# A change to a kernel

A Trainium2 kernel in Tile for eight cores. Each change is traced through the code before it is run; then its result is given, and at the end why.

## The inputs

From the reference program:

~~~python
kernel_name = 'mk_decoder_preln_d1_seqx_r8_05e152'
~~~

The reference program's inputs, by name, type and shape, before any split over the cores:

~~~text
x: bfloat16 [32, 128, 128]
ctx_1024: bfloat16 [32, 128, 128]
L0_attn_w_qkv: bfloat16 [384, 128]
L0_attn_w_out: bfloat16 [128, 128]
L0_xattn_Wq: bfloat16 [128, 128]
L0_xattn_bq: bfloat16 [128]
L0_xattn_Wk: bfloat16 [128, 128]
L0_xattn_bk: bfloat16 [128]
L0_xattn_Wv: bfloat16 [128, 128]
L0_xattn_bv: bfloat16 [128]
L0_xattn_Wo: bfloat16 [128, 128]
L0_xattn_bo: bfloat16 [128]
L0_ffn_gate_w: bfloat16 [128, 8]
L0_ffn_w1: bfloat16 [8, 128, 512]
L0_ffn_w2: bfloat16 [8, 512, 128]
~~~

## The kernel

This version passes the check below.

~~~python
import contextlib
import numpy as np
import ml_dtypes
import concourse.bass as bass
from concourse import mybir
F32 = mybir.dt.float32
BF = mybir.dt.bfloat16
I32 = mybir.dt.int32
U32 = mybir.dt.uint32
AF = mybir.ActivationFunctionType
ALU = mybir.AluOpType
AX = mybir.AxisListType
ET = mybir.EngineType
NEG = -1.0e30
SCALE = float(1.0 / np.sqrt(8.0))
EPS = 1e-5
REC_LO, REC_HI = 1.0e-25, 1.0e25
def input_shard_spec():
    s = (("core_a", "core_b", "hbm"), None, None)
    return {"x": s, "ctx_1024": s}
def _constants():
    i = np.arange(128)
    ident = np.eye(128, dtype=np.float32)
    j = np.arange(128)
    perm = np.zeros((128, 128), np.float32)
    perm[8 * (j // 8) + (j % 8 + 4) % 8, j] = 1.0
    qq = np.arange(32)[:, None]
    ko = np.arange(64)[None, :]
    d = qq + 32 - ko
    self_gen = np.where((d >= 0) & (d < 32), 0.0, NEG)
    self_first = np.where((d >= 0) & (d < 32) & (ko >= 32), 0.0, NEG)
    w = 15 - d
    cross_gen = np.where((w >= 0) & (w < 16), 0.0, NEG)
    cross_first = np.where((w >= 0) & (w < 16) & (w <= qq), 0.0, NEG)
    def rows(m, r0=0):
        z = np.zeros((128, m.shape[1]), np.float32)
        z[r0:r0 + m.shape[0]] = m
        return z
    mk = [np.tile(np.concatenate([first, gen, gen, gen], axis=1), (4, 1))
          for gen, first in ((self_gen, self_first), (cross_gen, cross_first))]
    e32r = np.tile(np.eye(32), (4, 1))
    vmask = ((i % 32) // 8)[:, None] == np.arange(4)[None, :]
    vm = np.repeat(vmask[:, :, None], 128, axis=2).astype(np.float32).reshape(128, 512)
    ow = np.zeros((128, 160), np.float32)
    ow[:, 32:] = 1.0
    cba = [ident, perm, mk[0], e32r, vm, mk[1], ow]
    inv = 1.0 / 10000.0 ** (np.arange(0, 8, 2, dtype=np.float64) / 8)
    ang = np.arange(128)[None, :] * inv[(i % 4)][:, None]
    sgn = np.where(i % 8 < 4, -1.0, 1.0)[:, None]
    t, j = np.arange(128)[:, None], np.arange(32)[None, :]
    m_self = np.where(j >= 31 - t, 0.0, NEG)
    m_cross = np.where(j[:, :16] <= t, 0.0, NEG)
    iota = np.tile(np.arange(8, dtype=np.float64), (128, 1))
    cf = np.concatenate([np.cos(ang), np.sin(ang) * sgn, iota, m_self, m_cross], axis=1).astype(np.float32)
    bf = ml_dtypes.bfloat16
    return np.concatenate(cba, axis=1).astype(bf), cf
def kernel(tc, ins, outs):
    nc = tc.nc
    cba_np, cf_np = _constants()
    cba_d = nc.inline_tensor(cba_np.view(np.uint8), name="cba").bitcast(BF)
    cf_d = nc.inline_tensor(cf_np, name="cf")
    V, S, T, G = nc.vector, nc.scalar, nc.tensor, nc.gpsimd
    with tc.sbuf_pool(name="sb", bufs=1) as sb, tc.sbuf_pool(name="wk", bufs=3) as wk, \
            tc.sbuf_pool(name="fb", bufs=1) as fb, tc.tile_pool(name="dr", bufs=1, space=bass.MemoryType.DRAM) as dr, \
            tc.psum_pool(name="pX", bufs=1) as pX, tc.psum_pool(name="pS", bufs=2) as pS, \
            tc.psum_pool(name="pM", bufs=3) as pM:
        x = sb.tile([128, 2, 2, 128], BF, name="x")
        wn = sb.tile([128, 8, 128], BF, name="wn")
        cba = sb.tile([128, cba_np.shape[1]], BF, name="cbat")
        cf = sb.tile([128, 312], F32, name="cft")
        ctx = sb.tile([128, 2, 2, 128], BF, name="ctx")
        def load_tokens(eng, t, p, src):
            eng.dma_start(out=t[:, p].rearrange("m q c -> m (q c)"),
                          in_=src[2 * p:2 * p + 2].flatten().rearrange("(m f) -> m f", f=256))
        load_tokens(nc.sync, x, 0, ins["x"])
        load_tokens(nc.sync, x, 1, ins["x"])
        nc.scalar.dma_start(out=wn[:, 0:3, :], in_=ins["L0_attn_w_qkv"].rearrange("(g p) c -> p g c", p=128))
        nc.sync.dma_start(out=cba[:, 0:544], in_=cba_d[:, 0:544])
        nc.sync.dma_start(out=cf[:], in_=cf_d[:, :])
        nc.scalar.dma_start(out=cba[:, 544:], in_=cba_d[:, 544:])
        for p in range(2):
            load_tokens(nc.sync, ctx, p, ins["ctx_1024"])
        for k, nm in enumerate(["L0_attn_w_out", "L0_xattn_Wq", "L0_xattn_Wk", "L0_xattn_Wv", "L0_xattn_Wo"]):
            nc.sync.dma_start(out=wn[:, 3 + k, :], in_=ins[nm][:, :])
        bqk = sb.tile([128, 2], BF, name="bqk")
        nc.sync.dma_start(out=bqk[:, 0:1], in_=ins["L0_xattn_bq"].rearrange("(c o) -> c o", o=1))
        nc.sync.dma_start(out=bqk[:, 1:2], in_=ins["L0_xattn_bk"].rearrange("(c o) -> c o", o=1))
        bvo = sb.tile([128, 4, 128], BF, name="bvo")
        V.memset(bvo[:], 0.0)
        nc.sync.dma_start(out=bvo[0:1, 0, :], in_=ins["L0_xattn_bv"].rearrange("(o c) -> o c", o=1))
        nc.sync.dma_start(out=bvo[0:1, 1, :], in_=ins["L0_xattn_bo"].rearrange("(o c) -> o c", o=1))
        nc.sync.dma_start(out=bvo[0:1, 2, :], in_=ins["L0_xattn_bq"].rearrange("(o c) -> o c", o=1))
        nc.sync.dma_start(out=bvo[0:1, 3, :], in_=ins["L0_xattn_bk"].rearrange("(o c) -> o c", o=1))
        gw = sb.tile([128, 8], BF, name="gw")
        nc.sync.dma_start(out=gw[:], in_=ins["L0_ffn_gate_w"][:, :])
        w1 = sb.tile([128, 8, 512], BF, name="w1")
        w2 = sb.tile([128, 8, 512], BF, name="w2")
        for e0 in range(0, 8, 2):
            nc.sync.dma_start(out=w1[:, e0:e0 + 2, :], in_=ins["L0_ffn_w1"][e0:e0 + 2].rearrange("e c f -> c e f"))
            nc.sync.dma_start(out=w2[:, e0:e0 + 2, :].rearrange("p e (k c) -> p e k c", k=4),
                              in_=ins["L0_ffn_w2"][e0:e0 + 2].rearrange("e (p k) c -> p e k c", k=4))
        def splitter(t):
            o = [0]
            def take(n):
                a = t[:, o[0]:o[0] + n]
                o[0] += n
                return a
            return take
        take = splitter(cba)
        ident, perm = take(128), take(128)
        mk_self = take(256)
        e32 = take(32)
        vm = take(512).rearrange("p (v t) -> p v t", v=4)
        mk_cross = take(256)
        ow = take(160)
        cosT, sinT, iota = cf[:, 0:128], cf[:, 128:256], cf[:, 256:264]
        masks = {32: cf[:, 264:296], 16: cf[:, 296:312]}
        base_e = sb.tile([128, 512], F32, name="base_e")
        mhalf = sb.tile([128, 2], F32, name="mhalf")
        G.memset(mhalf[:], -0.5)
        G.memset(base_e[:], float(np.e))
        bqkf = sb.tile([128, 2], F32, name="bqkf")
        wT = sb.tile([128, 10, 128], BF, name="wT")
        xnT = sb.tile([128, 4, 160], BF, name="xnT")
        xnTs = sb.tile([128, 4, 160], BF, name="xnTs")
        ctxT = sb.tile([128, 4, 160], BF, name="ctxT")
        QKs = sb.tile([128, 4, 2, 160], BF, name="QKs")
        Ks = QKs[:, :, 1, :]
        Kc = sb.tile([128, 4, 160], BF, name="Kc")
        zf = sb.tile([128, 512], BF, name="zf")
        V.memset(zf[:], 0.0)
        for t in (xnTs, QKs[:, :, 1, :], ctxT, Kc):
            V.memset(t[:, :, 0:32], 0.0)
        dep = mybir.DependencyInfo(mybir.DependencyClass.NoSync, mybir.DependencyReason.DATA)
        rstd = [None]
        def behind_rstd(i):
            tc.add_manual_dep(i.ins, rstd[0].ins.name, dep, reason='Pool order')
        Vflat = [sb.tile([128, 2304], BF, name=n) for n in ("Vws", "Vwc")]
        Vws, Vwc = (t[:].rearrange("p (c h a d) -> p c h a d", c=8, h=16, a=2) for t in Vflat)
        def window_consts(k, eng):
            t = (Vws, Vwc)[k]
            i = eng.memset(Vflat[k][:].bitcast(F32), 0.0)
            if eng is G:
                behind_rstd(i)
        window_consts(0, V)
        def window_ones(k):
            t = (Vws, Vwc)[k]
            for a in range(2):
                behind_rstd(G.memset(t[64 * a:64 * a + 64, :, :, a, 8:9], 1.0))
        xfT = sb.tile([128, 2, 256], BF, name="xfT")
        cw = sb.tile([128, 4, 8], F32, name="cw")
        gate_tiles = [(sb.tile([128, 2], F32, name="t%d" % p), sb.tile([128, 2, 2, 8], F32, name="eq%d" % p))
                      for p in range(2)]
        xo = sb.tile([128, 2, 256], BF, name="xo")
        acc = sb.tile([128, 2, 2, 128], F32, name="acc")
        every = sb.tile([128, 2, 8, 256], BF, name="every")
        recs = sb.tile([128, 4, 16, 2], F32, name="recs")
        bad = sb.tile([128, 4, 32], BF, name="bad")
        scr = dr.tile([8, 160, 256], BF, name="scr")
        xres = pX.tile([128, 2, 2, 128], F32, name="xres")
        def wt(shape, dtype, name, bufs=None):
            return wk.tile(shape, dtype, name=name) if bufs is None else wk.tile(shape, dtype, name=name, bufs=bufs)
        def st():
            return pS.tile([128, 2, 512], F32, name="S", tag="S")
        def mt():
            return pM.tile([128, 512], F32, name="m", tag="m")
        def mtb():
            return pM.tile([128, 1024], BF, name="mb", tag="m")
        last_exp = [None]
        def evac(eng, out, in_):
            if eng is S:
                S.copy(out=out, in_=in_)
            else:
                V.tensor_copy(out=out, in_=in_)
        def norm_T(src, eng, out):
            s6 = wt([128, 2, 6], F32, name="s6")
            mv = wt([128, 2, 2], F32, name="mv")
            rs = wt([128, 2], F32, name="rs")
            xn = wt([128, 2, 128], BF, name="xn")
            for q in range(2):
                V.bn_stats(out=s6[:, q, :], in_=src[:, q, :])
            for q in range(2):
                V.bn_aggr(out=mv[:, q, :], in_=s6[:, q, :])
            V.tensor_scalar(out=rs[:], in0=mv[:, :, 1], scalar1=EPS, scalar2=None, op0=ALU.add)
            rstd[0] = G.tensor_tensor(out=rs[:], in0=rs[:], in1=mhalf[:], op=ALU.pow)
            yield
            for q in range(2):
                V.tensor_scalar(out=xn[:, q, :], in0=src[:, q, :], scalar1=mv[:, q, 0:1], scalar2=rs[:, q:q + 1],
                                op0=ALU.subtract, op1=ALU.mult)
            px = mtb()
            for q in range(2):
                T.transpose(px[:, 128 * q:128 * q + 128], xn[:, q, :], ident)
            evac(eng, out, px[:, 0:256] if len(out.shape) == 2 else
                 px[:, 0:256].rearrange("c (q b t) -> c b t q", q=2, b=2))
        def by_time(t, p):
            return t[:, 2 * p:2 * p + 2, 32:160].rearrange("c b (t q) -> c b t q", q=2)
        def s_tile(mk, g):
            S2 = st()
            S2v = S2[:].rearrange("p j (b c x) -> p j c b x", b=2, c=2)
            for c in range(2):
                for j in range(2):
                    R = slice(64 * g + 32 * j, 64 * g + 32 * j + 32)
                    T.matmul(S2v[:, j, c].rearrange("p b (v q) -> p b v q", v=4), lhsT=mk[R, 128 * c:128 * c + 128],
                             rhs=e32[R].unsqueeze(1).unsqueeze(1).to_broadcast([32, 2, 4, 32]),
                             start=(c == 0), stop=False, skip_group_check=True)
            return S2
        def project(p, OT, wo, bias):
            OTv = OT[:].rearrange("d (m q) -> d q m", q=2)
            for q in range(2):
                if bias is not None:
                    T.matmul(xres[:, p, q, :], lhsT=ow[:, 32:160], rhs=bias, start=False, stop=False, skip_group_check=True)
                T.matmul(xres[:, p, q, :], lhsT=OTv[:, q, :], rhs=wo, start=False, stop=True, skip_group_check=True)
        def guard(kind):
            r = recs[:, kind].rearrange("p h a -> p (h a)")
            low = wt([128, 32], BF, name="low")
            V.tensor_scalar(out=low[:], in0=r, scalar1=REC_LO, scalar2=None, op0=ALU.is_lt)
            V.scalar_tensor_tensor(out=bad[:, kind, :], in0=r, scalar=REC_HI, in1=low[:], op0=ALU.is_gt, op1=ALU.max)
        def attention(p, Q, K, Vw, mk, kind, wo, bias, evac_eng):
            P = wt([128, 4, 2, 2, 4, 32], BF, name="P", bufs=2)
            Ss = [s_tile(mk, g) for g in range(2)]
            for bb in range(2):
                for g in range(2):
                    S2 = Ss[g]
                    S2v = S2[:].rearrange("p j (b c v q) -> p j b c v q", b=2, c=2, v=4)
                    for qb in range(4):
                        for j in range(2):
                            R = slice(64 * g + 32 * j, 64 * g + 32 * j + 32)
                            a, c = qb // 2, qb % 2
                            T.matmul(S2v[64 * a:64 * a + 64, j, bb, c], lhsT=K[R, 2 * p + bb, 32 * qb:32 * qb + 64],
                                     rhs=Q[R, bb, :, 32 * qb:32 * qb + 32], start=False, stop=True,
                                     skip_group_check=True)
                for g in range(2):
                    last_exp[0] = S.activation(
                        out=P[:, 2 * g:2 * g + 2, bb].rearrange("p j c v q -> p j (c v q)"),
                        in_=Ss[g][:, :, 256 * bb:256 * bb + 256], func=AF.Exp, scale=SCALE)
            yield
            On = wt([128, 2, 128], BF, name="On")
            Om = mt()
            O = Om[:, 0:288].rearrange("p (h a d) -> p h a d", a=2, d=9)
            for h in range(16):
                r, v = h // 4, h % 4
                for bb in range(2):
                    for c in range(2):
                        j = 2 * bb + c
                        T.matmul(O[32 * j:32 * j + 32, h], lhsT=P[:, r, bb, c, v, :], rhs=Vw[:, 4 * p + j, h],
                                 start=True, stop=True, skip_group_check=True)
            rec = recs[:, kind]
            V.reciprocal(out=rec, in_=O[:, :, :, 8])
            if kind == 3:
                guard(kind)
            V.tensor_tensor(out=On[:].rearrange("p a (h d) -> p h a d", d=8), in0=O[:, :, :, 0:8],
                            in1=rec.unsqueeze(3).to_broadcast([128, 16, 2, 8]), op=ALU.mult)
            if kind != 3:
                guard(kind)
            yield "on%d" % kind
            ps = mtb()
            for a in range(2):
                T.transpose(ps[:, 128 * a:128 * a + 128], On[:, a, :], ident)
            OT = wt([128, 256], BF, name="OT")
            evac(evac_eng, OT[:].rearrange("p (b a x) -> p a b x", b=2, a=2), ps[:, 0:256].rearrange("p (a b x) -> p a b x", a=2, b=2))
            project(p, OT, wo, bias)
            yield
        def vwin(p, src, w, bias, Vw):
            pv = mt()
            for bb in range(2):
                for c in range(2):
                    o = pv[:, (2 * bb + c) * 128:(2 * bb + c) * 128 + 128]
                    T.matmul(o, lhsT=src[:, 2 * p + bb, 32 * c:32 * c + 128], rhs=w,
                             start=True, stop=bias is None, skip_group_check=True)
                    if bias is not None:
                        T.matmul(o, lhsT=ow[:, 32 * c:32 * c + 128], rhs=bias, start=False, stop=True, skip_group_check=True)
            for a in range(2):
                S.copy(out=Vw[64 * a:64 * a + 64, 4 * p:4 * p + 4, :, a, 0:8],
                       in_=pv[64 * a:64 * a + 64].rearrange("p (c h d) -> p c h d", c=4, d=8))
        def init_xres():
            T.matmul(xres[:].rearrange("m p q c -> m (p q c)"), lhsT=ident, rhs=x[:].rearrange("m p q c -> m (p q c)"),
                     start=True, stop=False, skip_group_check=True)
        def mask_q(Q, bb, qr):
            V.tensor_tensor(out=Q[:, bb], in0=vm, in1=qr.unsqueeze(1).to_broadcast([128, 4, 128]), op=ALU.mult)
        def self_attn(p):
            yield from norm_T(x[:, p], S, by_time(xnTs, p))
            yield
            pq = st()
            B = slice(2 * p, 2 * p + 2)
            for j, k in enumerate((0, 1, 2, 3)):
                T.matmul(pq[:, j // 2, (j % 2) * 256:(j % 2) * 256 + 256], lhsT=wT[:, k, :], rhs=xnTs[:, B, 32:160],
                         start=True, stop=True)
            yield
            Q = wt([128, 2, 4, 128], BF, name="Q", bufs=2)
            for bb in range(2):
                t1 = wt([128, 2, 128], BF, name="t1")
                t2 = wt([128, 2, 128], BF, name="t2")
                for j, (t, cs) in enumerate(((t1, cosT), (t2, sinT))):
                    V.tensor_tensor(out=t[:], in0=pq[:, j, :].rearrange("p (k b t) -> p b k t", k=2, b=2)[:, bb],
                                    in1=cs.unsqueeze(1).to_broadcast([128, 2, 128]), op=ALU.mult)
                V.tensor_tensor(out=QKs[:, 2 * p + bb, :, 32:160], in0=t1[:], in1=t2[:], op=ALU.add)
                mask_q(Q, bb, QKs[:, 2 * p + bb, 0, 32:160])
            vwin(p, xnTs, wT[:, 4, :], None, Vws)
            yield
            yield from attention(p, Q, Ks, Vws, mk_self, p, wT[:, 5, :], None, S)
        def cross_attn(p, evac_eng):
            yield from norm_T(xres[:, p], evac_eng, by_time(xnT, p))
            yield
            pq = mt()
            B = slice(2 * p, 2 * p + 2)
            T.matmul(pq[:, 0:256], lhsT=wT[:, 6, :], rhs=xnT[:, B, 32:160], start=True, stop=True)
            yield
            qr = wt([128, 2, 128], BF, name="qr")
            S.activation(out=qr[:], in_=pq[:, 0:256].rearrange("p (b t) -> p b t", b=2), func=AF.Identity,
                         bias=bqkf[:, 0:1], scale=1.0)
            Q = wt([128, 2, 4, 128], BF, name="Q", bufs=2)
            for bb in range(2):
                mask_q(Q, bb, qr[:, bb, :])
            yield
            yield from attention(p, Q, Kc, Vwc, mk_cross, 2 + p, wT[:, 9, :], bvo[:, 1, :], evac_eng)
        def gate_top2(p):
            pg = mt()
            t, eq = gate_tiles[p]
            m8 = wt([128, 2, 8], F32, name="m8")
            ix = wt([128, 2, 8], U32, name="ix")
            df = wt([128, 2], F32, name="df")
            for q in range(2):
                T.matmul(pg[:, q * 8:q * 8 + 8], lhsT=xfT[:, p, q * 128:q * 128 + 128], rhs=gw[:], start=True, stop=True)
            for q in range(2):
                V.max(out=m8[:, q, :], in_=pg[:, q * 8:q * 8 + 8])
            V.tensor_tensor(out=df[:], in0=m8[:, :, 1], in1=m8[:, :, 0], op=ALU.subtract)
            for q in range(2):
                V.max_index(out=ix[:, q, :], in_max=m8[:, q, :], in_values=pg[:, q * 8:q * 8 + 8])
            V.tensor_tensor(out=eq[:], in0=iota.unsqueeze(1).unsqueeze(1).to_broadcast([128, 2, 2, 8]),
                            in1=ix[:, :, 0:2].unsqueeze(3).to_broadcast([128, 2, 2, 8]), op=ALU.is_equal)
            G.tensor_tensor(out=t[:], in0=base_e[:, 0:2], in1=df[:], op=ALU.pow)
        def gate_weights(p):
            t, eq = gate_tiles[p]
            s1 = wt([128, 2], F32, name="s1")
            c12 = wt([128, 2, 2], F32, name="c12")
            u = wt([128, 2, 2, 8], F32, name="u")
            V.tensor_scalar(out=s1[:], in0=t[:], scalar1=1.0, scalar2=None, op0=ALU.add)
            V.reciprocal(out=c12[:, :, 0], in_=s1[:])
            V.tensor_tensor(out=c12[:, :, 1], in0=t[:], in1=c12[:, :, 0], op=ALU.mult)
            V.tensor_tensor(out=u[:], in0=eq[:], in1=c12[:].unsqueeze(3).to_broadcast([128, 2, 2, 8]), op=ALU.mult)
            V.tensor_tensor(out=cw[:, 2 * p:2 * p + 2, :], in0=u[:, :, 0], in1=u[:, :, 1], op=ALU.add)
        def ffn_in(p, eng):
            yield from norm_T(xres[:, p], eng, xfT[:, p, :])
            yield "xf" if p == 0 else None
            gate_top2(p)
            yield
            V.tensor_copy(out=acc[:, p], in_=xres[:, p])
            gate_weights(p)
            yield
        def layer(p, last=S):
            yield from self_attn(p)
            yield from cross_attn(p, last)
            yield from ffn_in(p, last)
        def qkv_weights():
            pw = mtb()
            for k, (s, idm) in enumerate([(0, ident), (1, ident), (0, perm), (1, perm), (2, ident)]):
                T.transpose(pw[:, k * 128:k * 128 + 128], wn[:, s, :], idm)
            S.copy(out=wT[:, 0:5, :].rearrange("p k c -> p (k c)"), in_=pw[:, 0:640])
        def rest_of_weights():
            pw2 = mtb()
            for k in range(5):
                T.transpose(pw2[:, k * 128:k * 128 + 128], wn[:, 3 + k, :], ident)
            S.copy(out=wT[:, 5:10, :].rearrange("p k c -> p (k c)"), in_=pw2[:, 0:640])
        def context_kv(p):
            pc = mtb()
            for q in range(2):
                T.transpose(pc[:, q * 128:q * 128 + 128], ctx[:, p, q, :], ident)
            S.copy(out=by_time(ctxT, p), in_=pc[:, 0:256].rearrange("c (q b t) -> c b t q", q=2, b=2))
            yield
            B = slice(2 * p, 2 * p + 2)
            pk = mt()
            T.matmul(pk[:, 0:256], lhsT=wT[:, 7, :], rhs=ctxT[:, B, 32:160], start=True, stop=True)
            S.activation(out=Kc[:, B, 32:160], in_=pk[:, 0:256].rearrange("p (b t) -> p b t", b=2), func=AF.Identity,
                         bias=bqkf[:, 1:2], scale=1.0)
            vwin(p, ctxT, wT[:, 8, :], bvo[:, 0, :], Vwc)
            yield
        ready = set()
        def step(*gens):
            for g in gens:
                if g in ready:
                    continue
                if next(g, None) in ("xf", "on3"):
                    ready.add(g)
        def finish_gens(*gens):
            for g in gens:
                for _ in g:
                    pass
        steps = [(p, e) for p in range(2) for e in range(8)]
        Hs, hTs = {}, {}
        def up(i, H=None, ks=range(4)):
            p, e = steps[i]
            if H is None:
                H = st()
            Hs[i] = H
            Hv = H[:].rearrange("p j (k t) -> p (j k) t", k=2)
            w1v = w1[:, e, :].rearrange("p (f k) -> p k f", k=4)
            for k in ks:
                T.matmul(Hv[:, k, :], lhsT=w1v[:, k, :], rhs=xfT[:, p, :], start=True, stop=True)
        def act(i, hT=None):
            if hT is None:
                hT = wt([128, 4, 256], BF, name="hT", bufs=6)
            hTs[i] = hT
            return S.activation(out=hT[:], in_=Hs[i][:].rearrange("p j (k t) -> p (j k) t", k=2), func=AF.Gelu)
        def down(i):
            p, e = steps[i]
            hT = hTs[i]
            Y = mt()
            Yv = Y[:, 0:256].rearrange("p (b c) -> p b c", b=2)
            for q in range(2):
                for k in range(4):
                    T.matmul(Yv[:, q, :], lhsT=hT[:, k, q * 128:q * 128 + 128], rhs=w2[:, e, k * 128:k * 128 + 128],
                             start=(k == 0), stop=(k == 3))
            for q in range(2):
                src = acc[:, p, q, :]
                dst = xo[:, p, 128 * q:128 * q + 128] if e == 7 else acc[:, p, q, :]
                V.scalar_tensor_tensor(out=dst, in0=Yv[:, q, :], scalar=cw[:, 2 * p + q, e:e + 1], in1=src,
                                       op0=ALU.mult, op1=ALU.add)
        def send(p):
            ev = every[:, p]
            with tc.collective(replica_groups=[list(range(8))], shared_outs=[ev], sems=1) as cc:
                (recv,) = cc.sems
                cc.remote_dma_broadcast_einops(ev, xo[:, p, :], remote_sem=recv, repeat="R p f -> S p R f")
                cc.wait_inc(recv, 16, acquire=[ev])
            o = outs[0].rearrange("(r p b) (t q) c -> p (b t) r (q c)", p=2, b=2, q=2)
            nc.sync.dma_start(out=o[p], in_=ev)
        with contextlib.nullcontext():
            A, B = layer(0), layer(1, V)
            C0, C1 = context_kv(0), context_kv(1)
            f = mt()
            for _ in range(8):
                T.matmul(f[:], lhsT=zf[:, 0:128], rhs=zf[:], start=True, stop=True)
            step(A)
            qkv_weights()
            step(A)
            step(A)
            step(B)
            init_xres()
            window_ones(0)
            window_consts(1, G)
            window_ones(1)
            behind_rstd(G.tensor_copy(out=bqkf[:], in_=bqk[:]))
            step(A)
            step(B)
            rest_of_weights()
            step(C0, C1)
            step(A)
            step(B)
            step(C0)
            step(A)
            step(B)
            step(C1)
            while ready != {A, B}:
                step(A)
                step(B)
            NB = 2
            pf = mt()
            H = st()
            up(0, H, (0,))
            T.matmul(pf[0:1, 0:128], lhsT=ow[:, 32:33], rhs=bad[:].rearrange("p k x -> p (k x)"), start=True, stop=True)
            up(0, H, (1, 2, 3))
            flag = wt([1, 1], I32, name="flag", bufs=1)
            V.tensor_reduce(out=flag[:], in_=pf[0:1, 0:128], axis=AX.X, op=ALU.max)
            ready.clear()
            step(A)
            step(B)
            up(1)
            for i in range(NB):
                g = act(i)
                if i == 0:
                    tc.add_manual_dep(g.ins, last_exp[0].ins.name, dep, reason="keep the table sets apart")
        def exact_attention(k, W, qn, kv, out):
            nc.sync.dma_start(out=scr[k, 0:32, :], in_=zf[0:32, 0:256])
            nc.sync.dma_start(out=scr[k, 32:160, :], in_=kv[:])
            KV = fb.tile([128, 32, 256], BF, name="KV")
            pr = fb.tile([128, 32, 128], F32, name="pr")
            sx = fb.tile([128, 32, 16], F32, name="sx")
            mx = fb.tile([128, 16], F32, name="mx")
            o = fb.tile([128, 128], F32, name="o")
            src = scr[k, 33 - W:33 - W + 128, :]
            nc.sync.dma_start(out=KV[:, 0:W, :], in_=bass.AP(src.tensor, src.offset, [[256, 128], [256, W], [1, 256]]))
            p4 = pr[:, 0:W, :].rearrange("p w (h d) -> p w h d", d=8)
            sw = sx[:, 0:W, :]
            V.tensor_tensor(out=pr[:, 0:W, :], in0=KV[:, 0:W, 0:128], in1=qn.unsqueeze(1).to_broadcast([128, W, 128]), op=ALU.mult)
            V.tensor_reduce(out=sw, in_=p4, axis=AX.X, op=ALU.add)
            V.scalar_tensor_tensor(out=sw, in0=sw, scalar=SCALE, in1=masks[W].unsqueeze(2).to_broadcast([128, W, 16]),
                                   op0=ALU.mult, op1=ALU.add)
            V.tensor_reduce(out=mx[:], in_=sw.rearrange("p w h -> p h w"), axis=AX.X, op=ALU.max)
            V.tensor_tensor(out=sw, in0=sw, in1=mx[:].unsqueeze(1).to_broadcast([128, W, 16]), op=ALU.subtract)
            G.tensor_tensor(out=sw, in0=base_e[:, 0:W * 16].rearrange("p (w h) -> p w h", h=16), in1=sw, op=ALU.pow)
            V.tensor_reduce(out=mx[:], in_=sw.rearrange("p w h -> p h w"), axis=AX.X, op=ALU.add)
            V.reciprocal(out=mx[:], in_=mx[:])
            V.tensor_tensor(out=p4, in0=KV[:, 0:W, 128:256].rearrange("p w (h d) -> p w h d", d=8),
                            in1=sw.unsqueeze(3).to_broadcast([128, W, 16, 8]), op=ALU.mult)
            V.tensor_reduce(out=o[:], in_=pr[:, 0:W, :].rearrange("p w c -> p c w"), axis=AX.X, op=ALU.add)
            V.tensor_tensor(out=out.rearrange("p (h d) -> p h d", d=8), in0=o[:].rearrange("p (h d) -> p h d", d=8),
                            in1=mx[:].unsqueeze(2).to_broadcast([128, 16, 8]), op=ALU.mult)
        def exact_project(p, Ox, wo, bias):
            ps = mtb()
            for bb in range(2):
                T.transpose(ps[:, 128 * bb:128 * bb + 128], Ox[:, bb, :], ident)
            OT = wt([128, 256], BF, name="OT")
            V.tensor_copy(out=OT[:], in_=ps[:, 0:256])
            project(p, OT, wo, bias)
        def exact_pair(p):
            Ox = fb.tile([128, 2, 128], BF, name="Ox")
            for bb in range(2):
                b = 2 * p + bb
                qn = fb.tile([128, 128], F32, name="qn")
                kv = fb.tile([128, 256], BF, name="kv")
                tp, pv = mtb(), mt()
                for k in range(2):
                    T.transpose(tp[:, 128 * k:128 * k + 128], QKs[:, b, k, 32:160], ident)
                T.matmul(pv[:, 0:128], lhsT=xnTs[:, b, 32:160], rhs=wT[:, 4, :], start=True, stop=True)
                V.tensor_copy(out=qn[:], in_=tp[:, 0:128])
                V.tensor_copy(out=kv[:, 0:128], in_=tp[:, 128:256])
                V.tensor_copy(out=kv[:, 128:256], in_=pv[:, 0:128])
                exact_attention(b, 32, qn[:], kv, Ox[:, bb, :])
            exact_project(p, Ox, wT[:, 5, :], None)
            finish_gens(norm_T(xres[:, p], V, by_time(xnT, p)))
            for bb in range(2):
                b = 2 * p + bb
                qn = fb.tile([128, 128], F32, name="qn")
                kv = fb.tile([128, 256], BF, name="kv")
                pm = mt()
                for k, (src, w, bias) in enumerate(((xnT, 6, 2), (ctxT, 7, 3), (ctxT, 8, 0))):
                    o = pm[:, 128 * k:128 * k + 128]
                    T.matmul(o, lhsT=src[:, b, 32:160], rhs=wT[:, w, :], start=True, stop=False, skip_group_check=True)
                    T.matmul(o, lhsT=ow[:, 32:160], rhs=bvo[:, bias, :], start=False, stop=True, skip_group_check=True)
                V.tensor_copy(out=qn[:], in_=pm[:, 0:128])
                V.tensor_copy(out=kv[:], in_=pm[:, 128:384])
                exact_attention(4 + b, 16, qn[:], kv, Ox[:, bb, :])
            exact_project(p, Ox, wT[:, 9, :], bvo[:, 1, :])
        unsafe = nc.values_load(flag[0:1, 0:1], min_val=0, max_val=256)
        with tc.If(unsafe != 0):
            init_xres()
            for p in range(2):
                exact_pair(p)
            finish_gens(norm_T(xres[:, 0], V, xfT[:, 0, :]))
            gate_top2(0)
            for i in range(NB):
                up(i)
                act(i, hTs[i])
        with contextlib.nullcontext():
            step(A)
            step(B)
            up(NB)
            step(B)
            for i in range(NB, 16):
                act(i)
                down(i - 2)
                step(B)
                if i + 1 < 16:
                    up(i + 1)
                if i == 9:
                    send(0)
            down(14)
            down(15)
            send(1)
~~~

## The check

Each version is built for the chip and then run in the instruction-level simulator with its race detector on. The run must end, and the outputs must be finite and agree with the reference within bounds. A version can fail by a data race, a semaphore race, a deadlock, NaN or inf, wrong values, a read of memory that it has not written, or a refusal by the build. The simulator fills memory that was never written with NaN and refuses most reads of bytes that still belong to an earlier tile. Tile gives a tile its slot at its first write; tiles of one tag take their slots in the order in which the code first writes them, while other ready work may be reordered; a deadlock over slots is found when the kernel is built.

## Change 1, to the kernel above

~~~diff
--- before.py
+++ after.py
@@ -132,7 +132,11 @@
         for t in (xnTs, QKs[:, :, 1, :], ctxT, Kc):
             V.memset(t[:, :, 0:32], 0.0)
         dep = mybir.DependencyInfo(mybir.DependencyClass.NoSync, mybir.DependencyReason.DATA)
-        rstd = [None]
+        rstd, xf_T, S_last = [None], [None], {}
+        def warm(out, after):
+            n = out.shape[-1]
+            w = T.matmul(out, lhsT=zf[:, 0:128], rhs=zf[:, 0:n], start=True, stop=True, skip_group_check=True)
+            tc.add_manual_dep(w.ins, after.ins.name, dep, reason="PE order")
         def behind_rstd(i):
             tc.add_manual_dep(i.ins, rstd[0].ins.name, dep, reason='Pool order')
         Vflat = [sb.tile([128, 2304], BF, name=n) for n in ("Vws", "Vwc")]
@@ -189,7 +193,7 @@
                                 op0=ALU.subtract, op1=ALU.mult)
             px = mtb()
             for q in range(2):
-                T.transpose(px[:, 128 * q:128 * q + 128], xn[:, q, :], ident)
+                xf_T[0] = T.transpose(px[:, 128 * q:128 * q + 128], xn[:, q, :], ident)
             evac(eng, out, px[:, 0:256] if len(out.shape) == 2 else
                  px[:, 0:256].rearrange("c (q b t) -> c b t q", q=2, b=2))
         def by_time(t, p):
@@ -226,7 +230,7 @@
                         for j in range(2):
                             R = slice(64 * g + 32 * j, 64 * g + 32 * j + 32)
                             a, c = qb // 2, qb % 2
-                            T.matmul(S2v[64 * a:64 * a + 64, j, bb, c], lhsT=K[R, 2 * p + bb, 32 * qb:32 * qb + 64],
+                            S_last[g] = T.matmul(S2v[64 * a:64 * a + 64, j, bb, c], lhsT=K[R, 2 * p + bb, 32 * qb:32 * qb + 64],
                                      rhs=Q[R, bb, :, 32 * qb:32 * qb + 32], start=False, stop=True,
                                      skip_group_check=True)
                 for g in range(2):
@@ -234,8 +238,11 @@
                         out=P[:, 2 * g:2 * g + 2, bb].rearrange("p j c v q -> p j (c v q)"),
                         in_=Ss[g][:, :, 256 * bb:256 * bb + 256], func=AF.Exp, scale=SCALE)
             yield
+            Om = mt()
+            if kind == 3:
+                for k in (0, 0, 1):
+                    warm(Om[:, 288:512], S_last[k])
             On = wt([128, 2, 128], BF, name="On")
-            Om = mt()
             O = Om[:, 0:288].rearrange("p (h a d) -> p h a d", a=2, d=9)
             for h in range(16):
                 r, v = h // 4, h % 4
@@ -455,11 +462,13 @@
             NB = 2
             pf = mt()
             H = st()
+            warm(H[:, 0, :], xf_T[0])
             up(0, H, (0,))
             T.matmul(pf[0:1, 0:128], lhsT=ow[:, 32:33], rhs=bad[:].rearrange("p k x -> p (k x)"), start=True, stop=True)
             up(0, H, (1, 2, 3))
             flag = wt([1, 1], I32, name="flag", bufs=1)
             V.tensor_reduce(out=flag[:], in_=pf[0:1, 0:128], axis=AX.X, op=ALU.max)
+            unsafe = nc.values_load(flag[0:1, 0:1], min_val=0, max_val=256)
             ready.clear()
             step(A)
             step(B)
@@ -530,7 +539,6 @@
                 V.tensor_copy(out=kv[:], in_=pm[:, 128:384])
                 exact_attention(4 + b, 16, qn[:], kv, Ox[:, bb, :])
             exact_project(p, Ox, wT[:, 9, :], bvo[:, 1, :])
-        unsafe = nc.values_load(flag[0:1, 0:1], min_val=0, max_val=256)
         with tc.If(unsafe != 0):
             init_xres()
             for p in range(2):
@@ -542,12 +550,14 @@
                 act(i, hTs[i])
         with contextlib.nullcontext():
             step(A)
-            step(B)
+            down(0)
             up(NB)
+            step(B)
             step(B)
             for i in range(NB, 16):
                 act(i)
-                down(i - 2)
+                if i > 2:
+                    down(i - 2)
                 step(B)
                 if i + 1 < 16:
                     up(i + 1)
~~~

### Trace

1. Hunks in order.
 - (a) `rstd, xf_T, S_last = [None], [None], {}` and a new helper `warm`. It issues a PE matmul of `zf` into a given PSUM slice, plus a NoSync edge behind `after`.
 - (b) `norm_T` records its last transpose in `xf_T[0]`.
 - (c) `attention` records the last score matmul per g in `S_last[g]`.
 - (d) `Om = mt()` moves above `On`. For kind 3, three `warm` calls write `Om[:, 288:512]` (tag "m").
 - (e) `warm(H[:, 0, :], xf_T[0])` comes before `up(0, H, (0,))` (tag "S").
 - (f) `values_load` of `flag` moves from just before the `If` to just after the reduce.
 - (g) After the `If`: `down(0)` moves ahead of `up(NB)` and both `step(B)` calls. The loop skips `down` at i = 2.

2. Operands of `warm`. For `Om[:, 288:512]`, n = 224: lhsT `zf[:, 0:128]`, rhs `zf[:, 0:224]`, both BF in SBUF. The output is 128 partitions by 224 fp32 at byte 1152 of a 2048-byte bank, ending at 2048. For `H[:, 0, :]`, n = 512, exactly one bank. The Trainium skill's PSUM page limits a matmul output to one bank of 512 fp32, and both fit. `zf` is BF [128, 512], filled by `V.memset(zf[:], 0.0)` before any use, so every product is a finite zero.

3. Do the edges point backwards? `tc.add_manual_dep(w.ins, after.ins.name, ...)` has the argument order of `behind_rstd`: the new instruction waits on the named one. `S_last[0]` and `S_last[1]` are assigned in the g loop before the `yield` that precedes the warms, so both keys exist in B's kind 3. If A traced another attention in between, the entry would still be an older PE instruction. `xf_T[0]` was set by some `norm_T` already traced when the while loop ends. All edges lead from a PE instruction to an earlier PE one, so no cycle arises.

4. Can the warms damage O? Both share Om's bank, and `start=True` clears that bank's written bits. Each O matmul is a single `start=True, stop=True` contraction over 128 rows, and none adds to a previous value. Clearing bits therefore loses nothing, and columns 0:288 lie apart from 288:512. The reciprocal and the multiply read only `O[:, :, :, 8]` and `O[:, :, :, 0:8]`. Columns 288:512 are read by nobody.

5. Could a warm run on PE while V reads Om's bank? The warms are traced before V's reads, and Tile orders any same-bank pair of two engines within a tensor, so V waits for them even though the columns differ. The earlier occupant of the slot must be released before the first warm writes. Row tiles: the warm and the O matmuls contract over all 128 rows, and the 32-row score matmuls write other tiles (`Ss`). No bank conflict.

6. Slot order for tag "m" with 3 slots. Om's first write was its h = 0 matmul; now it is the first warm, in the same generator step with no other "m" tile written between. `On` is in the wk pool under another tag. This move leaves the sequence of "m" first writes unchanged. Om may simply be taken before the exponentials end. Its release needs the O matmuls, which need P, which needs the exps, which need S tiles and PE work already traced. None of these needs a later "m" slot.

7. H in hunk (e). The slot is taken by the warm instead of by k = 0. `pf` is a different tag, so "S" order stays. Both generators are past their score tiles: A stands at "xf", B at "on3", after its exps. Bank 0 of H holds k = 0 and k = 1, columns 0:256 and 256:512. The warm writes zeros to 0:512, then `up(0, H, (0,))` and k = 1 overwrite both halves with `start=True`. The write-after-write overlap is tracked, and the skill states that matmuls complete in program order. `act(0)` reads banks 0 and 1 only after all four ks. Nothing stale remains.

8. The moved `values_load`. `flag` is written by `V.tensor_reduce` on the line before. That needs `pf`, which needs `bad` for kinds 0 to 3. `guard(3)` runs before `yield "on3"`, so all four parts are already traced. Could an engine waiting for the flag block work that the flag needs? Everything it needs precedes it, and later lines (`step(A)`, `step(B)`, `up(1)`, `act`) feed nothing into it. No later line rewrites `flag` (bufs=1, one tile). `unsafe` is bound before `tc.If(unsafe != 0)`, in the same scope. Closed.

9. `down(0)` early: are its inputs final? It reads `hTs[0]`, `w2`, `cw[:, 0:2]` and `acc[:, 0]`. A's steps: after "xf", `step(A)` before the `If` does `gate_top2(0)`; the `step(A)` after the `If` does `V.tensor_copy(out=acc[:, p], ...)` and `gate_weights(0)`. That `step(A)` directly precedes `down(0)`. In the exact branch, `act(i, hTs[i])` rewrites the same hT and `gate_top2(0)` rewrites t and eq, both inside the `If`. Nothing of B touches p = 0.

10. B's count of steps. Before: `step(B)`, `up(2)`, `step(B)`. Now: `down(0)`, `up(2)`, `step(B)`, `step(B)`. Still two. The first does the norm statistics up to the inner yield, the second the transposes into xfT. Loop trip i = 2 does `gate_top2(1)`, and i = 3 does acc and weights. `up(8)`, the first reader of `xfT[:, 1]`, comes at i = 7; `down(8)` at i = 10.

11. Loop by hand. i = 2: act(2), no down, step(B), up(3). i = 3: down(1). i = 9: down(7), which writes `xo[:, 0]` at e = 7, then `send(0)`. i = 15: down(13), followed by down(14) and down(15). Each of 0 to 15 occurs once and acc is summed in order. For "m", Y of down(0) now precedes B's px; Y is freed by V's two accumulations, which need nothing from B's px or its later steps. For "S", `up(2)` reuses a slot read by acts already traced. hT has 6 slots and is released sooner than before.

12. Weighing. No certain fault was found. The riskiest new access is the warm matmul into Om's bank beside V's reads; the whole-overwrite O matmuls and the bank tracking close it. Next is the early `values_load`, closed by `flag`'s inputs all being traced before it. The forecast is a pass, with a small remainder for how the early register load meets the scheduler.

Verdict before the run: it passes the check (chance of passing: 88 in 100).

### Result

The version passed the check.

## Why change 1 passed

A near version read memory that it had not written, or went out of bounds:

~~~text
concourse.bass_interp.WorkerFailure: Worker process crashed during simulation: 1 (exit code 1), 2 (exit code 1), 3 (exit code 1), 4 (exit code 1), 5 (exit code 1), 6 (exit code 1), 7 (exit code 1), 8 (exit code 1)
Worker 1 raised RuntimeError: Attempt to read data for sbuf tensor acc_180 (id: 35) accessed memory that's uninitialized
(The other workers' errors are in this exception's `raised`, and on stderr.)
~~~

From that version to this one:

~~~diff
--- before.py
+++ after.py
@@ -550,6 +550,6 @@
                 act(i, hTs[i])
         with contextlib.nullcontext():
+            step(A)
             down(0)
-            step(A)
             up(NB)
             step(B)
~~~

The easiest place to break is the early `down(0)`. For e = 0 its `V.scalar_tensor_tensor` reads `src = acc[:, p, q, :]`, and before any `down` has run `acc` has a single writer for p = 0: `V.tensor_copy(out=acc[:, p], in_=xres[:, p])` in `ffn_in`, which runs only when generator A takes its step after the `If`. `cw` for p = 0 is written in that same step, by `gate_weights(0)`. Tile orders a read behind the writes already traced, so the position of the calls in the program decides the case. Here `step(A)` stands directly before `down(0)`, and both buffers are written first.

The near version has `down(0)` before `step(A)`. Its message, "sbuf tensor acc_180 ... uninitialized", names the buffer that this one line fills, and the order of those two lines is the whole difference between the versions.

The fillers do no harm: the `warm` in `H[:, 0, :]` is overwritten by `start=True` matmuls, and `Om[:, 288:512]` is never read. `values_load` follows the `V.tensor_reduce` that writes `flag`, and nothing rewrites `flag` later.

On a chip. No chip run of this version is shown, and a pass in the simulator leaves that open.

The trace in hindsight. The forecast was right. Step 9 decided it: it finds the writer of `acc[:, 0]` and `cw` in the `step(A)` that "directly precedes `down(0)`", which is exactly what the near version reverses. Step 7 has the layout of H right: 4 by 256 columns do fill two banks of 512. Steps 10 and 11 recount correctly: two B steps before the loop, and each `down` from 0 to 15 once. Step 10 is false in calling `up(8)` "the first reader of `xfT[:, 1]`": `gate_top2(1)`, which the same step places at i = 2, reads it earlier as the lhsT of its matmuls. That read also follows the `step(B)` that fills `xfT[:, 1]`, so the forecast does not change. The pass settles, for the simulator, the doubt in step 12 about the early register load; step 6's account of when Om's slot is taken rests on the stated slot rule.

To carry over. When a consumer call is moved among generator steps in a Tile kernel, find which step writes each buffer it reads and check that this step is traced before the consumer.
